# A change to a kernel

A Trainium2 kernel in Tile. Each change is traced through the code before it is run; then its result is given, and at the end why.

## The inputs

The reference program's inputs, by name, type and shape:

~~~text
x: float32 [6250, 128]
src: int32 [106250]
dst: int32 [106250]
edge_weight: float32 [106250]
L0_gnn_W1l: float32 [128, 128]
L0_gnn_b1l: float32 [128]
L0_gnn_W1r: float32 [128, 128]
L0_gnn_W2l: float32 [128, 128]
L0_gnn_b2l: float32 [128]
L0_gnn_W2r: float32 [128, 128]
L1_gnn_W_conv: float32 [128, 64]
L1_gnn_b_conv: float32 [64]
L1_gnn_W_lin: float32 [64, 128]
L1_gnn_b_lin: float32 [128]
L2_gnn_W1: float32 [128, 128]
L2_gnn_b1: float32 [128]
L2_gnn_W2: float32 [128, 128]
L2_gnn_b2: float32 [128]
L3_gnn_batch_ptr: int32 [11]
L3_gnn_W: float32 [3, 4, 128, 128]
L3_gnn_bias: float32 [3, 128]
L3_gnn_gamma: float32 [3, 128]
L3_gnn_beta: float32 [3, 128]
~~~

## The kernel

This version passes the check below. Parts that the changes do not touch are left out, as marked.

~~~python
from contextlib import ExitStack
import concourse.bass as bass
import concourse.tile as tile
from concourse import mybir
from concourse._compat import with_exitstack
from concourse.bass import ds
from concourse.masks import make_identity
F32 = mybir.dt.float32
BF16 = mybir.dt.bfloat16
FR = mybir.dt.float32r
U8 = mybir.dt.uint8
F16 = mybir.dt.float16
# ... lines 13 to 20 left out
P = 128
N = 6250
E = 106250
D = 128
DH = 64
NW = -(-N // P)
# ... lines 27 to 30 left out
J = 48
CW = 512
WPC = CW // P
RUNS = [(6, 4), (3, 3), (4, 4)]
SHAPE = [n for count, n in RUNS for _ in range(count)]
START = [sum(SHAPE[:c]) for c in range(len(SHAPE))]
NC = len(SHAPE)
KD = 17
# ... lines 39 to 41 left out
NEAR = 3
ND = 9
GW = range(START[ND], NW)
NG = len(GW)
PAIRS = [slice(w, min(w + 2, NW)) for w in GW[::2]]
KX = 2
KG = KD + KX
G_ROOM = P + KX * P // KD
RPP = -(-(ROWS + P + KX * P // KD + 1) // P)
L = RPP * KD
SLOTS, LOADS, STEP, HOTS, GROUP = 30, 12, 2, 5, 4
GROUPS = -(-KG // HOTS)
F_KEY, F_DST = 0, KD + 2 * J
F_CELL, F_LOW, F_W = F_DST + KD, F_DST + 2 * KD, F_DST + 3 * KD
# ... lines 56 to 66 left out
BASE = [START[c] * P * NW * P for c in range(NC)] + [NW * P * NW * P]
# ... lines 68 to 76 left out
def load_weights(nc, a, const, work, ps, ident, tags):
# ... lines 78 to 84 left out
    def transposed(name, ap):
        raw = work.tile([P, P], F32, name="raw", tag=tags[0])
        nc.scalar.dma_start(raw[:], ap)
        pt = ps.tile([P, P], F32, name="pt", tag=tags[1])
# ... lines 89 to 115 left out
def kernel_body(ctx: ExitStack, tc: tile.TileContext, a: dict, out: bass.AP):
    nc = tc.nc
    top = ctx.enter_context(tc.tile_pool(name="top", bufs=1))
    dram = ctx.enter_context(tc.tile_pool(name="dram", bufs=1, space=DRAM))
    ident = top.tile([P, P], F32, name="ident")
# ... lines 121 to 143 left out
    with tc.tile_pool(name="setup", bufs=1) as setup, \
            tc.tile_pool(name="ps_setup", bufs=2, space=PSUM) as ps:
# ... lines 146 to 190 left out
        dst = setup.tile([P, L + 2 * J], F32, name="dst")
# ... lines 192 to 206 left out
        nc.vector.tensor_reduce(dmin[:], by_row(dst[:, main]), AX.X, ALU.min)
        nc.vector.tensor_reduce(dmax[:], by_row(dst[:, main]), AX.X, ALU.max)
# ... lines 209 to 223 left out
        clow = setup.tile([P, NG], F32, name="clow")
        nc.gpsimd.iota(clow[:], pattern=[[P, NG]], base=GW[0] * P, channel_multiplier=0,
                       allow_small_or_imprecise_dtypes=True)
        ctop = setup.tile([P, NG], F32, name="ctop")
# ... lines 228 to 232 left out
        nc.vector.tensor_scalar(wor[:], row[:], -1.0, float(P * RPP + 1), op0=ALU.mult, op1=ALU.add)
        def rows(t):
            return t[:].unsqueeze(1).to_broadcast([P, NG, RPP])
        def regions(t):
            return t[:].unsqueeze(2).to_broadcast([P, NG, RPP])
        meets = setup.tile([P, NG, RPP], F32, name="meets")
        m2 = setup.tile([P, NG, RPP], F32, name="m2")
        ends = setup.tile([P, 2 * NG + 1], F32, name="ends")
# ... lines 241 to 244 left out
        nc.vector.tensor_reduce(ends[:, :NG], m2[:], AX.X, ALU.max)
        nc.vector.tensor_mul(m2[:], meets[:], rows(row))
        nc.vector.tensor_reduce(ends[:, NG:2 * NG], m2[:], AX.X, ALU.max)
        nc.vector.tensor_reduce(ends[:, 2 * NG:], odd[:, 0:5], AX.X, ALU.max)
        n = 2 * NG + 1
        et = ps.tile([P, P], F32, name="et")
        nc.tensor.transpose(et[:n, :], ends[:], ident[:])
# ... lines 252 to 254 left out
        nc.tensor.matmul(eb[:, :n], most[:].to_broadcast([n, P]), ident[:n, :n], start=True, stop=True)
        nc.vector.tensor_scalar(first[:], eb[:, :NG], -1.0, float(P * RPP), op0=ALU.mult, op1=ALU.add)
        nc.vector.tensor_scalar_min(first[:], first[:], float(ROWS))
        span = setup.tile([P, NG], F32, name="span")
        nc.vector.tensor_sub(span[:], eb[:, NG:2 * NG], first[:])
        nc.vector.tensor_scalar(span[:], span[:], float(G_ROOM), None, op0=ALU.is_gt)
        nc.vector.tensor_reduce(odd[:, 5:6], span[:], AX.X, ALU.max)
        nc.vector.tensor_tensor(odd[:, 5:6], odd[:, 5:6], eb[:, 2 * NG:n], op=ALU.max)
# ... lines 263 to 265 left out
    with tc.If(go == 1) as fork:
        usual_way(tc, a, out, dram, ident, part, first, keys, recs, edges, counts, weights, fills, empty)
    with fork.Else():
        general_way(tc, a, out, dram, ident, part)
@with_exitstack
def usual_way(ctx, tc, a, out, dram, ident, part, first, keys, recs, edges, counts, weights, fills, empty):
    nc = tc.nc
    const = ctx.enter_context(tc.tile_pool(name="const", bufs=1))
    tabs = ctx.enter_context(tc.tile_pool(name="tabs", bufs=1))
    work = ctx.enter_context(tc.tile_pool(name="work", bufs=2))
    ps_acc = ctx.enter_context(tc.tile_pool(name="ps_acc", bufs=2, space=PSUM))
    ps = ctx.enter_context(tc.tile_pool(name="ps", bufs=4, space=PSUM))
    ident8 = const.tile([P, P], U8, name="ident8")
    nc.vector.tensor_copy(ident8[:], ident[:])
# ... lines 280 to 282 left out
    eps = const.tile([P, 1], F32, name="eps")
    nc.vector.memset(eps[:], LN_EPS)
# ... lines 285 to 291 left out
    nc.vector.tensor_add(stacked[:], ident[:, :DH], ident[:, DH:])
    wt = load_weights(nc, a, early, work, ps, ident, ("y", "pp"))
    def new(name, n, d=D):
        return work.tile([P, n, d], F32, name=name, tag=name)
    def table(name, room, dt=F32):
        return tabs.tile([P, NW, D], dt, name=name, tag=f"room{room}")
    STEPS = 7
    def columns_room(tag):
        room = tabs.tile([P, NW // STEPS, STEPS * CW], U8, name="slots", tag=tag)
        while True:
            for i in range(NW // STEPS):
                yield room[:, i]
    def split(hi, lo, x):
        nc.scalar.copy(hi, x)
        nc.vector.tensor_sub(lo, x, hi.bitcast(F32))
    def bank():
        return ps.tile([P, CW], F32, name="pp", tag="pp")
    def turned(x, d=D):
        n = x.shape[1]
        pt = bank()
        for j in range(n):
            nc.tensor.transpose(pt[:d, j * P:(j + 1) * P], x[:, j, :], ident[:])
        t = work.tile([P, CW], F32, name="xT", tag="xT")
        nc.scalar.copy(t[:d, :n * P], pt[:d, :n * P])
        return t[:d]
    def times(n, xt, w, d=D):
        pm = bank()
        for j in range(n):
            nc.tensor.matmul(pm[:, j * d:(j + 1) * d], xt[:, j * P:(j + 1) * P], w, start=True, stop=True)
# ... lines 321 to 323 left out
    def per_feature(b, n):
        return b[:].unsqueeze(1).to_broadcast([P, n, b.shape[1]])
    def norm(dst, y):
        n = y.shape[1]
        st = work.tile([P, WPC, 6], F32, name="st")
        mv = work.tile([P, WPC, 2], F32, name="mv")
        for j in range(n):
            nc.vector.bn_stats(st[:, j, :], y[:, j, :])
            nc.vector.bn_aggr(mv[:, j, :], st[:, j, :])
        rs = work.tile([P, WPC], F32, name="rs")
        nc.scalar.activation(rs[:, :n], mv[:, :n, 1], AF.Sqrt, bias=eps[:, 0:1])
        nc.vector.reciprocal(rs[:, :n], rs[:, :n])
        for j in range(n):
            nc.vector.tensor_scalar(dst[:, j, :], y[:, j, :], mv[:, j, 0:1], rs[:, j:j + 1],
                                    op0=ALU.subtract, op1=ALU.mult)
    def columns(t, c, mat, dt, step, s0):
        cw, s1 = width(c), min(s0 + step, NW)
# ... lines 341 to 348 left out
    def accumulator():
        return ps_acc.tile([P, CW], F32, name="acc")
    def counted_sum(pool, c, parts, turns, own=False, wide_bufs=3, slots=None, since=0, until=NW, also=None):
        cw, acc, todo, t = width(c), accumulator(), [], None
        step = STEPS
        for s in range(since, until):
            r = (s - since) % step
            if r == 0:
                t = next(slots) if slots is not None else pool.tile([P, step * CW], U8, name="cols", tag="cols")
                t = columns(t, c, counts, U8, min(step, until - s), s)
                if own:
                    for j, w in enumerate(windows_of(c)):
                        if s <= w < min(s + step, until):
                            loop = t[:, (w - s) * cw + j * P:(w - s) * cw + (j + 1) * P]
                            nc.vector.tensor_tensor(loop, loop, ident8[:], op=ALU.add)
            if not todo:
                n, engine = turns[0]
                turns.append(turns.pop(0))
                wide = pool.tile([P, n * CW], FR, name=f"wide{engine}", tag=f"wide{engine}", bufs=wide_bufs)
                n = min(n, step - r, until - s)
                copy = nc.vector.tensor_copy if engine == "v" else nc.scalar.copy
                copy(wide[:, :n * cw], t[:, r * cw:(r + n) * cw])
                todo = [wide[:, i * cw:(i + 1) * cw] for i in range(n)]
            cols = todo.pop(0)
            for into, of_block, begin, end in [(acc, parts, since, until)] + ([also] if also else []):
# ... lines 374 to 379 left out
        return acc
    def sums_room():
        return work.tile([P, CW], F32, name="agg", tag="agg")
    def evicted(acc, cw, more=None):
        if more is not None:
            nc.vector.tensor_add(more[:, :cw], acc[:, :cw], more[:, :cw])
            return more
        t = sums_room()
        nc.scalar.copy(t[:, :cw], acc[:, :cw])
        return t
    scattered = {}
    kept = ctx.enter_context(tc.tile_pool(name="kept", bufs=1))
# ... lines 392 to 401 left out
    def both(hi, lo):
        return lambda s: [hi[:, s, :], lo[:, s, :]]
    KNOWN, AHEAD = START[ND], 8
    halves = {c: dram.tile([P, width(c)], F32, name=f"half{c}") for c in range(1, NC)}
    early_parts = {c: dram.tile([P, width(c)], F32, name=f"early{c}") for c in range(AHEAD)}
# ... lines 407 to 409 left out
    def fetched_sums(part):
        t = sums_room()
        nc.scalar.dma_start(t[:, :part.shape[1]], part[:])
        return t
    def mean_conv(c, acc, wl, more=None):
        n, ws = of(c)
        po = times(n, evicted(acc, width(c), more), wl)
        y = new("y", n)
        nc.vector.tensor_tensor(y[:], po, per_node(invdeg, ws, D), op=ALU.mult)
        return y
    def plus_product(y, x, w, bias):
        n = y.shape[1]
        nc.vector.tensor_add(y[:], y[:], times(n, turned(x), w))
        nc.vector.tensor_add(y[:], y[:], per_feature(bias, n))
# ... lines 424 to 428 left out
    def scatter(mat, dt, vals, i):
# ... lines 430 to 432 left out
        for k in range(KD):
            ins = nc.gpsimd.indirect_dma_start(
                out=mat[:], out_offset=bass.IndirectOffsetOnAxis(ap=celli[:, i, k:k + 1], axis=0),
                in_=vals[:, i, k:k + 1], in_offset=None,
                bounds_check=mat.shape[0] - 1, oob_is_err=False).ins
# ... lines 438 to 443 left out
            mine.append(in_line(ins))
            yield ins
        queue.append(mine[-1])
    class Paced:
        PRODUCTS, GROUP, FIRST = 3.4, 8, 80
# ... lines 449 to 456 left out
        def product(self, ins, n):
            self.products += n
            if self.todo and self.products >= self.begun * self.PRODUCTS:
                self.begun += self.GROUP
                self.some(self.GROUP, ins)
# ... lines 462 to 465 left out
    t0hi, t0lo, t1lo = table("t00", 0, FR), table("t01", 1, FR), table("t11", 3, FR)
    x = table("x", 2)
    load_nodes(nc.scalar, x, slice(0, NW))
    with tc.tile_pool(name="counted", bufs=2) as counted, tc.tile_pool(name="cells", bufs=1) as cells, \
            tc.tile_pool(name="hots", bufs=2) as hots, \
            tc.tile_pool(name="ps_half", bufs=1, space=PSUM) as ps_half, \
            tc.tile_pool(name="ps_deg", bufs=1, space=PSUM) as ps_deg:
# ... lines 473 to 484 left out
        def cell(i, m):
            c0, c1 = chunks_near(i)[0], chunks_near(i)[-1]
            dst, source = m[:, F_DST:F_DST + KD], m[:, F_CELL:F_CELL + KD]
            mine = m[:, F_KEY + J:F_KEY + J + KD].unsqueeze(2).to_broadcast([P, KD, J])
            same = hots.tile([P, KD, J], BF16, name="same", bufs=1)
            before = hots.tile([P, KD, J], BF16, name="before", bufs=1)
            f1 = work.tile([P, KD], F32, name="f1")
            f2 = work.tile([P, KD], F32, name="f2")
            f3 = work.tile([P, KD], F32, name="f3")
            low = work.tile([P, KD], I32, name="low")
# ... lines 495 to 501 left out
            nc.vector.tensor_reduce(f1[:], same[:], AX.X, ALU.add)
            nc.vector.tensor_scalar_add(cval[:, i, :], f1[:], 1.0)
            nc.vector.scalar_tensor_tensor(f2[:], source, float(width(c0)), dst, op0=ALU.mult, op1=ALU.add)
            nc.vector.tensor_sub(f2[:], f2[:], m[:, F_LOW:F_LOW + KD])
            nc.vector.tensor_scalar_add(f2[:], f2[:], float(BASE[c0] - START[c0] * P))
            if c0 < c1:
                turn, step = START[c1] * P, BASE[c1] - BASE[c0] - (START[c1] - START[c0]) * P
                f4 = work.tile([P, KD], F32, name="f4")
                if width(c0) == width(c1):
                    nc.vector.tensor_scalar(f4[:], dst, float(turn), float(step), op0=ALU.is_ge, op1=ALU.mult)
                else:
                    f5 = work.tile([P, KD], F32, name="f5")
                    nc.vector.tensor_scalar(f5[:], source, float(width(c1) - width(c0)), float(step),
                                            op0=ALU.mult, op1=ALU.add)
                    nc.vector.scalar_tensor_tensor(f4[:], dst, float(turn), f5[:], op0=ALU.is_ge, op1=ALU.mult)
                nc.vector.tensor_add(f2[:], f2[:], f4[:])
            if (i + 1) * P > ROWS:
                nc.vector.scalar_tensor_tensor(f3[:], dst, float(NOWHERE), f3[:], op0=ALU.is_ge, op1=ALU.add)
            nc.vector.scalar_tensor_tensor(celli[:, i, :], f3[:], FAR, f2[:], op0=ALU.mult, op1=ALU.max)
            nc.vector.tensor_copy(low[:], m[:, F_LOW:F_LOW + KD])
            nc.vector.tensor_tensor(celli[:, i, :], celli[:, i, :], low[:], op=ALU.bitwise_or)
            nc.vector.tensor_scalar_add(dloc[:], dst, -float(near(i)[0] * P))
            if i in dense:
                ew = hots.tile([P, KD, J], F32, name="ew", bufs=1)
                nc.vector.tensor_tensor(ew[:], same[:], beside(m[:, F_W + 1:F_W + 1 + KD]), op=ALU.mult)
                nc.vector.tensor_reduce(f1[:], ew[:], AX.X, ALU.add)
# ... lines 528 to 536 left out
        def degrees(i):
            acc = ps_deg.tile([4, NEAR * P], F32, name="pd")
            dloc, lw = degs.pop(i)
            for k in range(KD):
                oh = hots.tile([P, NEAR * P], BF16, name="oh", bufs=8)
                nc.vector.tensor_scalar(oh[:], iota[:], dloc[:, k:k + 1], None, op0=ALU.is_equal)
                nc.tensor.matmul(acc[:], lw[:, k, :], oh[:], start=k == 0, stop=k == KD - 1)
            t = cells.tile([4, NEAR * P], F32, name="degT")
            nc.scalar.copy(t[:], acc[:])
            pt = bank()
            for j in range(NEAR):
                nc.tensor.transpose(pt[:, 4 * j:4 * j + 4], t[:, j * P:(j + 1) * P], ident[:4, :4])
            here = sums_deg[:, near(i)[0]:near(i)[-1] + 1, :]
            nc.vector.tensor_add(here, here, pt[:, :4 * NEAR].rearrange("p (n d) -> p n d", d=4))
        def norms(c):
            n, ws = of(c)
            g = sums_deg[:, ws, :]
            h = work.tile([P, WPC], F32, name="degh")
            h2 = work.tile([P, WPC], F32, name="degh2")
            nc.vector.tensor_scalar_max(h[:, :n], g[:, :, 3], 1.0)
            nc.vector.reciprocal(invdeg[:, ws], h[:, :n])
            nc.vector.tensor_scalar_add(h[:, :n], g[:, :, 3], 1.0)
            nc.scalar.activation(h[:, :n], h[:, :n], AF.Sqrt)
            nc.vector.reciprocal(dinv[:, ws], h[:, :n])
# ... lines 561 to 563 left out
            nc.scalar.activation(h[:, :n], h[:, :n], AF.Sqrt)
            nc.vector.reciprocal(h[:, :n], h[:, :n])
            nc.vector.scalar_tensor_tensor(dinvw[:, ws], h2[:, :n], 0.0, h[:, :n], op0=ALU.is_gt, op1=ALU.mult)
# ... lines 567 to 569 left out
        def fetch_chunk(c):
            fetched.update((i, fetch(i)) for i in fresh(c, seen))
            seen.update(fetched)
        def count_cells(c):
            for i in fresh(c, counted_blocks):
                cell(i, fetched.pop(i))
                for _ in scatter(counts, U8, cval, i):
                    pass
                counted_blocks.add(i)
# ... lines 579 to 586 left out
        t1hi = table("t10", 2, FR)
# ... lines 588 to 590 left out
        for c in range(NC):
# ... lines 592 to 600 left out
            if c > 0:
                also = ps_half.tile([P, CW], F32, name="half"), both(t1hi, t1lo), 0, START[c]
            acc = counted_sum(counted, c, both(t0hi, t0lo), [(2, "s")], slots=slots, also=also)
            if c > 0:
                nc.scalar.dma_start(halves[c][:], evicted(also[0], width(c))[:, :width(c)])
            x = new("h", n)
            nc.vector.tensor_add(x[:], t0hi[:, ws].bitcast(F32), t0lo[:, ws].bitcast(F32))
            y = mean_conv(c, acc, wt["w1l"][:])
            plus_product(y, x[:], wt["w1r"][:], wt["b1l"])
# ... lines 610 to 612 left out
            plus_product(x, h[:], wt["w2r"][:], wt["b2l"])
            nc.scalar.dma_start(bases[c][:], x[:])
            for e in range(2 * (c - ND + 1), 2 * (c - ND + 2)):
                if 0 <= e < AHEAD:
                    half = fetched_sums(halves[e]) if e > 0 else None
                    acc = counted_sum(counted, e, both(t1hi, t1lo), [(2, "s")], slots=slots,
                                      since=START[e], until=KNOWN)
                    nc.scalar.dma_start(early_parts[e][:], evicted(acc, width(e), half)[:, :width(e)])
# ... lines 621 to 624 left out
    gsrc = kept.tile([P, NG, KG], I32, name="gsrc")
    gdst = kept.tile([P, NG, KG], F32, name="gdst")
    gwgt = kept.tile([P, NG, KG], F32, name="gwgt")
    at = kept.tile([P, NG, 1 + KX], I32, name="gat")
    for i, w in enumerate(GW):
        begin = first[:, i:i + 1]
        nc.vector.tensor_scalar_add(at[:, i, 0:1], begin, part[:, 0:1])
        more = work.tile([P, 1], F32, name="more")
        nc.vector.tensor_scalar(more[:], begin, float(P), float(KD), op0=ALU.add, op1=ALU.mult)
        for j in range(KX):
            nc.vector.tensor_scalar(at[:, i, 1 + j:2 + j], more[:], part[:, 0:1], float(j * P),
                                    op0=ALU.add, op1=ALU.add)
    def gathered_edges(i, behind):
        m = kept.tile([P, NR], F32, name="gm", bufs=2)
        e = kept.tile([P, KX, 3], F32, name="ge", bufs=2)
        for t, table_of, j in [(m[:], recs, 0)] + [(e[:, j, :], edges, 1 + j) for j in range(KX)]:
            queue.append(in_line(nc.gpsimd.indirect_dma_start(
# ... lines 642 to 644 left out
        for ins in (nc.vector.tensor_scalar_add(gdst[:, i, :KD], m[:, R_DST:R_DST + KD], low),
                    nc.vector.tensor_copy(gsrc[:, i, :KD], m[:, R_CELL:R_CELL + KD]),
                    nc.vector.tensor_copy(gwgt[:, i, :KD], m[:, R_W:R_W + KD]),
                    nc.vector.tensor_scalar_add(gdst[:, i, KD:], e[:, :, 0], low),
                    nc.vector.tensor_copy(gsrc[:, i, KD:], e[:, :, 1]),
                    nc.vector.tensor_copy(gwgt[:, i, KD:], e[:, :, 2])):
            tc.add_manual_dep(ins.ins, behind.name, ORDER, reason="nothing waits for a fetch")
    wt |= load_hop_weights(nc, a, ctx.enter_context(tc.tile_pool(name="const2", bufs=1)))
    nc.vector.tensor_copy(wt["wk"][:, 12], ident[:])
    turns = [(2, "v"), (2, "s"), (2, "v"), (1, "s")]
    xr = tabs.tile([P, NW, D], F32, name="xr", tag="xr")
    with tc.tile_pool(name="counted2", bufs=2) as counted:
        t2 = table("t2", 0, FR)
        slots = columns_room("room1")
        for c in range(NC):
            n, ws = of(c)
            nc.scalar.dma_start(xr[:, ws], bases[c][:])
            half = fetched_sums(early_parts[c] if c < AHEAD else halves[c])
            acc = counted_sum(counted, c, both(t1hi, t1lo), turns, slots=slots,
                              since=KNOWN if c < AHEAD else START[c])
            y = mean_conv(c, acc, wt["w2l"][:], half)
            nc.vector.tensor_add(y[:], y[:], xr[:, ws])
            norm(xr[:, ws], y)
            pm = times(n, turned(xr[:, ws]), wt["wconv"][:], DH)
            u = new("u", n, DH)
            nc.vector.tensor_tensor(u[:], pm, per_node(dinv, ws, DH), op=ALU.mult)
            split(t2[:, ws, :DH], t2[:, ws, DH:], u[:])
        def sym_conv(c, sums, bias, d=D):
            n, ws = of(c)
            r = new("y", n, d)
            nc.vector.tensor_tensor(r[:], sums, per_node(dinv, ws, d), op=ALU.mult)
            nc.vector.tensor_add(r[:], r[:], per_feature(bias, n))
            return r
        def next_parts(c, hi, lo, x):
            n, ws = of(c)
            u = new("u", n)
            nc.vector.tensor_tensor(u[:], x, per_node(dinv, ws, D), op=ALU.mult)
            split(hi[:, ws], lo[:, ws], u[:])
        def summed(c, parts, w):
            return times(SHAPE[c], evicted(counted_sum(counted, c, parts, turns, own=True), width(c)), w)
        t3 = table("t30", 2, FR), table("t31", 3, FR)
        for c in range(NC):
            n, ws = of(c)
            agg = evicted(counted_sum(counted, c, lambda s: [t2[:, s, :]], turns, own=True,
                                      slots=slots), width(c))
            pr = bank()
            for j in range(n):
                nc.tensor.matmul(pr[:, j * DH:(j + 1) * DH], agg[:, j * P:(j + 1) * P], stacked[:],
                                 start=True, stop=True)
            r = sym_conv(c, pr[:, :n * DH].rearrange("p (n d) -> p n d", d=DH), wt["bconv"], DH)
            nc.vector.tensor_scalar_max(r[:], r[:], 0.0)
            po = times(n, turned(r, DH), wt["wlin"][:])
            y = new("h", n)
            nc.vector.tensor_tensor(y[:], po, per_feature(wt["blin"], n), op=ALU.add)
            nc.vector.tensor_add(y[:], y[:], xr[:, ws])
            norm(xr[:, ws], y)
            next_parts(c, *t3, xr[:, ws])
        t4 = table("t40", 0, FR), table("t41", 1, FR)
        for c in range(NC):
            n, ws = of(c)
            r = sym_conv(c, summed(c, both(*t3), wt["g1"][:]), wt["gb1"])
            nc.vector.tensor_scalar_max(r[:], r[:], 0.0)
            next_parts(c, *t4, r[:])
        hop_out, hid = table("hop", 2), table("hid", 3)
        residual = dram.tile([P, NW, D], F32, name="residual")
        stored = [dram.tile([P * NW, D], F32, name=f"stored{i}") for i in range(2)]
        def store(ws, i, t):
            nc.scalar.dma_start(stored[i].rearrange("(p w) d -> p w d", p=P)[:, ws, :], t[:, ws])
        paced.rest()
        LATE = NC - -(-NG // 2)
        for c in range(NC):
            n, ws = of(c)
            r = sym_conv(c, summed(c, both(*t4), wt["g2"][:]), wt["gb2"])
            nc.vector.tensor_add(r[:], r[:], xr[:, ws])
            norm(xr[:, ws], r)
            nc.scalar.dma_start(residual[:, ws, :], xr[:, ws])
            po = times(n, turned(xr[:, ws]), wt["wk"][:, 0])
            nc.vector.tensor_tensor(hid[:, ws], xr[:, ws], per_feature(wt["bias0"], n), op=ALU.add)
            nc.vector.tensor_add(hid[:, ws], hid[:, ws], po)
            last = nc.vector.tensor_tensor(hop_out[:, ws], xr[:, ws], per_node(dinvw, ws, D), op=ALU.mult)
            store(ws, 0, hop_out)
            for i in range(2 * (c - LATE), 2 * (c - LATE) + 2):
                if 0 <= i < NG:
                    gathered_edges(i, last.ins)
    early_pool.__exit__(None, None, None)
    ohs = ctx.enter_context(tc.tile_pool(name="ohs", bufs=3))
# ... lines 731 to 755 stand in the diff
                pm, m = bank(), min(2, n - b)
# ... lines 757 to 810 stand in the diff
                while self.begun and self.begun[0][0] is None:
                    self.begun.pop(0)
                while self.ends and len(self.begun) < 2:
                    self.begun.append([self.ends.pop(0), self.clock])
                idle = True
                for one in self.begun:
                    if one[0] and one[1] <= self.clock:
                        spent, wait = next(one[0], (0.0, None))
                        self.clock += spent
# ... lines 820 to 830 stand in the diff
                    in_offset=bass.IndirectOffsetOnAxis(ap=gsrc[:, i, k:k + 1], axis=0))
                self.pool += self.PACE
                self.lands.append(self.pool + self.LAND)
                self.asked += 1
        def slot(self, g):
            return (self.h * NG * KG + g) % SLOTS
        def hot(self, g):
            i, q = divmod(g % (NG * GROUPS), GROUPS)
            ks = slice(q * HOTS, min((q + 1) * HOTS, KG))
            m = ks.stop - ks.start
            oh = ohs.tile([P, HOTS, P], FR, name="oh")
# ... lines 842 to 880 stand in the diff
                self.turn()
                self.clock += 0.1
        def hop(self, h):
            for c in range(ND):
                cw, acc, t = width(c), accumulator(), None
                for s in range(NW):
                    self.wait(lambda: (h - 1, s) in self.when)
                    if s % STEP == 0:
                        t = columns(weighed[self.loads % 2][:, self.loads // 2 % (LOADS // 2), :], c, weights, F32, STEP, s)
                        self.loads += 1
                    nc.tensor.matmul(acc[:, :cw], tables[h][:, s, :], t[:, s % STEP * cw:(s % STEP + 1) * cw],
                                     start=s == 0, stop=s == NW - 1)
                    self.clock += self.DENSE * cw / CW
                    self.turn()
# ... lines 895 to 901 stand in the diff
        stream.wait(lambda: stream.h == 9 and not stream.ends and not any(one[0] for one in stream.begun))
def edge_rows(ap):
    return ap[J:J + P * G_RPP * K].rearrange("(p r k) -> p r k", p=P, k=K)
@with_exitstack
def general_way(ctx, tc, a, out, top_dram, ident, part):
    nc = tc.nc
    const = ctx.enter_context(tc.tile_pool(name="g_const", bufs=1))
    msgs = ctx.enter_context(tc.tile_pool(name="g_msgs", bufs=16))
    hots = ctx.enter_context(tc.tile_pool(name="g_hots", bufs=8))
    work = ctx.enter_context(tc.tile_pool(name="g_work", bufs=3))
    loop = ctx.enter_context(tc.tile_pool(name="g_loop", bufs=2))
    ps_sum = ctx.enter_context(tc.tile_pool(name="g_ps_sum", bufs=2, space=PSUM))
    ps_deg = ctx.enter_context(tc.tile_pool(name="g_ps_deg", bufs=1, space=PSUM))
    ps_t = ctx.enter_context(tc.tile_pool(name="g_ps_t", bufs=2, space=PSUM))
    ps_mm = ctx.enter_context(tc.tile_pool(name="g_ps_mm", bufs=2, space=PSUM))
    dram = ctx.enter_context(tc.tile_pool(name="g_dram", bufs=2, space=DRAM))
    iota = const.tile([P, P], F32, name="iota")
    nc.gpsimd.iota(iota[:], pattern=[[1, P]], base=0, channel_multiplier=0,
                   allow_small_or_imprecise_dtypes=True)
    wlow = const.tile([P, NW], F32, name="wlow")
    nc.gpsimd.iota(wlow[:], pattern=[[P, NW]], base=0, channel_multiplier=0,
                   allow_small_or_imprecise_dtypes=True)
    eps = const.tile([P, 1], F32, name="eps")
    nc.vector.memset(eps[:], LN_EPS)
    first = const.tile([P, NW], F32, name="first")
    npass = const.tile([P, 1], I32, name="npass")
    recs = dram.tile([P * G_RPP, G_NF * K], F32, name="g_recs", bufs=1)
    with tc.tile_pool(name="g_setup", bufs=1) as setup:
        src_sb = setup.tile([P, G_RPP, K], I32, name="src_sb")
        dst_sb = setup.tile([P, G_RPP, K], I32, name="dst_sb")
        rec = setup.tile([P, G_RPP, G_NF, K], F32, name="rec")
        nc.sync.dma_start(dst_sb[:], edge_rows(a["dst"]))
        nc.scalar.dma_start(src_sb[:], edge_rows(a["src"]))
        nc.sync.dma_start(rec[:, :, 2, :], edge_rows(a["edge_weight"]))
        nc.vector.tensor_copy(rec[:, :, 1, :], dst_sb[:])
        nc.scalar.copy(rec[:, :, 0, :], src_sb[:])
        nc.vector.memset(rec[:, :, 3, :], 1.0)
        nc.sync.dma_start(recs.rearrange("(p r) c -> p (r c)", p=P),
                          rec.rearrange("p r f k -> p (r f k)"))
        dmin = setup.tile([P, G_RPP], F32, name="dmin")
        dmax = setup.tile([P, G_RPP], F32, name="dmax")
        nc.vector.tensor_reduce(dmin[:], rec[:, :, 1, :], AX.X, ALU.min)
        nc.vector.tensor_reduce(dmax[:], rec[:, :, 1, :], AX.X, ALU.max)
        wtop = setup.tile([P, NW], F32, name="wtop")
        nc.vector.tensor_scalar_add(wtop[:], wlow[:], float(P))
        row = setup.tile([P, G_RPP], F32, name="row")
        nc.gpsimd.iota(row[:], pattern=[[1, G_RPP]], base=1, channel_multiplier=G_RPP,
                       allow_small_or_imprecise_dtypes=True)
        wor = setup.tile([P, G_RPP], F32, name="wor")
        nc.vector.tensor_scalar(wor[:], row[:], -1.0, float(P * G_RPP + 1), op0=ALU.mult, op1=ALU.add)
# ... lines 952 to 965 left out
        et = ps_t.tile([P, P], F32, name="pt")
        nc.tensor.transpose(et[:2 * NW, :], ends[:], ident[:])
# ... lines 968 to 970 left out
        nc.tensor.matmul(eb[:, :2 * NW], top[:].to_broadcast([2 * NW, P]), ident[:2 * NW, :2 * NW],
                         start=True, stop=True)
        nc.vector.tensor_scalar(first[:], eb[:, :NW], -1.0, float(P * G_RPP), op0=ALU.mult, op1=ALU.add)
# ... lines 974 to 979 left out
        nc.vector.tensor_scalar(mosti[:], most[:], 1.0, float(P - 1), op0=ALU.max, op1=ALU.add)
# ... lines 981 to 986 left out
    wt = load_weights(nc, a, const, work, ps_t, ident, ("m0", "pt"))
    wt |= load_hop_weights(nc, a, const)
    wk = wt["wk"]
    xr = const.tile([P, NW, D], F32, name="xr")
    hid = const.tile([P, NW, D], F32, name="hid")
# ... lines 992 to 999 left out
    def chunks(pt, pd, table, d, src, dl, rec, weighted, begun):
        for k in range(K):
# ... lines 1002 to 1005 left out
            oh = hots.tile([P, P], F32, name="oh")
            if weighted:
                nc.vector.tensor_scalar(oh[:], iota[:], dl[:, k:k + 1], rec[:, 2, k:k + 1],
                                        op0=ALU.is_equal, op1=ALU.mult)
            else:
                nc.vector.tensor_scalar(oh[:], iota[:], dl[:, k:k + 1], None, op0=ALU.is_equal)
            s, e = k == 0 and not begun, k == K - 1
            nc.tensor.matmul(pt, oh[:], m[:], start=s, stop=e)
            if pd is not None:
                nc.tensor.matmul(pd, oh[:], rec[:, 2:4, k], start=s, stop=e)
    def edge_sum(table, d, after, weighted=False, degrees=False):
# ... lines 1017 to 1021 left out
        with tc.For_i(0, passes):
            nc.vector.tensor_scalar(rows[:], rows[:], float(P), float(G_ROWS), op0=ALU.add, op1=ALU.min)
            with tc.For_i(0, NW) as w:
# ... lines 1025 to 1035 left out
                nc.vector.tensor_scalar(dl[:], rec[:, 1, :], low[:, 0:1], None, op0=ALU.subtract)
                pt = ps_sum.tile([P, D], F32, name="ps")
                pd = ps_deg.tile([P, 2], F32, name="pd") if degrees else None
                chunks(pt[:, :d], pd[:] if degrees else None, table, d, src, dl, rec, weighted, False)
                here = more[:, ds(w, 1), :d].rearrange("p o d -> p (o d)")
                nc.vector.tensor_add(here, here, pt[:, :d])
# ... lines 1042 to 1046 left out
    def turned(x, d=D):
        pt = ps_t.tile([P, P], F32, name="pt")
        nc.tensor.transpose(pt[:d, :], x, ident[:])
        t = work.tile([P, P], F32, name="xT", bufs=4)
        nc.scalar.copy(t[:d, :], pt[:d, :])
        return t[:d, :]
    def times(*pairs, d=D):
        pm = ps_mm.tile([P, D], F32, name="pm")
        for i, (xt, w) in enumerate(pairs):
            nc.tensor.matmul(pm[:, :d], xt, w, start=i == 0, stop=i == len(pairs) - 1)
        return pm[:, :d]
    def scaled(dst, x, col):
        nc.scalar.activation(dst, x, AF.Copy, scale=col)
    def inv_sqrt(dst, x, bias=0.0):
        root = work.tile([P, 1], F32, name="root")
        nc.scalar.activation(root[:], x, AF.Sqrt, bias=bias)
        nc.vector.reciprocal(dst, root[:])
    def norm(dst, y):
        st = work.tile([P, 6], F32, name="st")
        nc.vector.bn_stats(st[:], y)
        mv = work.tile([P, 2], F32, name="mv")
        nc.vector.bn_aggr(mv[:], st[:])
        rs = work.tile([P, 1], F32, name="rs")
        inv_sqrt(rs[:], mv[:, 1:2], eps[:, 0:1])
        nc.vector.tensor_scalar(dst, y, mv[:, 0:1], rs[:, 0:1], op0=ALU.subtract, op1=ALU.mult)
    def table(d=D):
        return dram.tile([NW * P, d], F32, name=f"table{d}")
    def store(t, w, x):
        nc.sync.dma_start(t[w * P:(w + 1) * P, :], x)
    def new(name, d=D):
        return work.tile([P, d], F32, name=name)
    def mean_conv(w, sums, wl, wr, bias, x):
        m = new("m0")
        scaled(m[:], sums, invdeg[:, w:w + 1])
        po = times((turned(m[:]), wl[:]), (turned(x), wr[:]))
        y = new("y0")
        nc.vector.tensor_add(y[:], po, bias[:])
        return y
    def after_0a(w, sums, degs):
# ... lines 1086 to 1088 left out
        nc.vector.reciprocal(invdeg[:, one], cnt[:, 0:1])
# ... lines 1090 to 1096 left out
        y = mean_conv(w, sums, wt["w1l"], wt["w1r"], wt["b1l"], xr[:, w])
        nc.vector.tensor_scalar_max(hid[:, w], y[:], 0.0)
        store(t0, w, hid[:, w])
    def after_0b(w, sums, _):
        y = mean_conv(w, sums, wt["w2l"], wt["w2r"], wt["b2l"], hid[:, w])
        nc.vector.tensor_add(y[:], y[:], xr[:, w])
        norm(xr[:, w], y[:])
        scaled(hid[:, w, :DH], times((turned(xr[:, w]), wt["wconv"][:]), d=DH), dinv[:, w:w + 1])
        store(t1, w, hid[:, w, :DH])
    def sym_conv(w, sums, bias, d=D):
        s = new("s1", d)
        nc.vector.tensor_add(s[:], sums, hid[:, w, :d])
        r = new("r1", d)
        nc.vector.scalar_tensor_tensor(r[:], s[:], dinv[:, w:w + 1], bias[:], op0=ALU.mult, op1=ALU.add)
        return r
    def after_1(w, sums, _):
        r = sym_conv(w, sums, wt["bconv"], DH)
        nc.vector.tensor_scalar_max(r[:], r[:], 0.0)
        po = times((turned(r[:], DH), wt["wlin"][:]))
        y = new("y1")
        nc.vector.tensor_add(y[:], po, wt["blin"][:])
        nc.vector.tensor_add(y[:], y[:], xr[:, w])
        norm(xr[:, w], y[:])
        scaled(hid[:, w], times((turned(xr[:, w]), wt["g1"][:])), dinv[:, w:w + 1])
        store(t2, w, hid[:, w])
    def after_2a(w, sums, _):
        r = sym_conv(w, sums, wt["gb1"])
        nc.vector.tensor_scalar_max(r[:], r[:], 0.0)
        scaled(hid[:, w], times((turned(r[:]), wt["g2"][:])), dinv[:, w:w + 1])
        store(t3, w, hid[:, w])
    def layer_start(w, l, h):
        po = times((turned(h), wk[:, 4 * l]))
        nc.vector.tensor_add(hid[:, w], h, wt[f"bias{l}"][:])
        nc.vector.tensor_add(hid[:, w], hid[:, w], po)
        u = new("u")
        scaled(u[:], h, dinvw[:, w:w + 1])
        store(hop_out, w, u[:])
    def after_2b(w, sums, _):
        r = sym_conv(w, sums, wt["gb2"])
        nc.vector.tensor_add(r[:], r[:], xr[:, w])
        norm(xr[:, w], r[:])
        layer_start(w, 0, xr[:, w])
    def after_3(l, k):
        def after(w, sums, _):
            xk = new("xk")
            scaled(xk[:], sums, dinvw[:, w:w + 1])
            po = times((turned(xk[:]), wk[:, 4 * l + k]))
            nc.vector.tensor_add(hid[:, w], hid[:, w], po)
            if k < 3:
                u = new("u")
                scaled(u[:], xk[:], dinvw[:, w:w + 1])
                store(hop_out, w, u[:])
                return
            h = new("h3")
            norm(h[:], hid[:, w])
            nc.vector.tensor_mul(h[:], h[:], wt[f"gamma{l}"][:])
            nc.vector.tensor_add(h[:], h[:], wt[f"beta{l}"][:])
# ... lines 1154 to 1159 left out
            norm(o[:], h[:])
# ... lines 1161 to 1179 left out
_INS = [
    "x", "src", "dst", "edge_weight",
# ... lines 1182 to 1186 left out
_FILL = {"src": 0, "dst": NOWHERE, "edge_weight": 0}
def kernel(**inputs):
    import concourse.bacc as bacc
    import numpy as np
    from concourse.bass_utils import run_bass_kernel_spmd
    nc = bacc.Bacc("TRN2", target_bir_lowering=False, num_devices=1)
    arrays, args = {}, {}
    for name in _INS:
# ... lines 1195 to 1198 left out
        args[name] = nc.dram_tensor(f"in_{name}", v.shape, mybir.dt.from_np(v.dtype), kind="ExternalInput").ap()
# ... lines 1200 to 1204 left out
~~~

## The check

Each version is built for the chip and then run in the instruction-level simulator with its race detector on. The run must end, and the outputs must be finite and agree with the reference within bounds. A version can fail by a data race, a semaphore race, a deadlock, NaN or inf, wrong values, a read of memory that it has not written, or a refusal by the build. The simulator fills memory that was never written with NaN and refuses most reads of bytes that still belong to an earlier tile. Tile gives a tile its slot at its first write; tiles of one tag take their slots in the order in which the code first writes them, while other ready work may be reordered; a deadlock over slots is found when the kernel is built.

## Change 1, to the kernel above

~~~diff
--- before.py
+++ after.py
@@ -731,25 +731,55 @@
     ps_g = ctx.enter_context(tc.tile_pool(name="ps_g", bufs=2, space=PSUM))
     fetched_rows = ohs.tile([P, SLOTS, D], F32, name="rows", bufs=1)
     weighed = [tabs.tile([P, LOADS // 2, STEP * CW], F32, name="weighed", tag=tag) for tag in ("room1", "xr")]
+    def turned_slowly(x, now):
+        n = x.shape[1]
+        pt = bank()
+        for j in range(n):
+            nc.tensor.transpose(pt[:, j * P:(j + 1) * P], x[:, j, :], ident[:])
+        yield n * now.TURN, 0.6
+        xt = work.tile([P, CW], F32, name="xT", tag="xT")
+        nc.scalar.copy(xt[:, :n * P], pt[:, :n * P])
+        yield 0.0, 1.2
+        return xt
+    def norm_slowly(dst, y, now):
+        n = y.shape[1]
+        st = work.tile([P, WPC, 6], F32, name="st")
+        mv = work.tile([P, WPC, 2], F32, name="mv")
+        for j in range(n):
+            nc.vector.bn_stats(st[:, j, :], y[:, j, :])
+            nc.vector.bn_aggr(mv[:, j, :], st[:, j, :])
+            yield 0.0, 0.7
+        rs = work.tile([P, WPC], F32, name="rs")
+        nc.scalar.activation(rs[:, :n], mv[:, :n, 1], AF.Sqrt, bias=eps[:, 0:1])
+        yield 0.0, 0.7
+        nc.vector.reciprocal(rs[:, :n], rs[:, :n])
+        for j in range(n):
+            nc.vector.tensor_scalar(dst[:, j, :], y[:, j, :], mv[:, j, 0:1], rs[:, j:j + 1],
+                                    op0=ALU.subtract, op1=ALU.mult)
+            yield 0.0, 0.6
     def hop_end(h, ws, acc, t, now, gathered):
         l, k = h // 3, h % 3 + 1
         n = ws.stop - ws.start
+        step = 0.4 + 0.2 * n
+        yield 0.0, 0.6
         y = new("y", n)
         if gathered:
             sums, part_sums = new("h", n), new("u", n)
             halves = acc[:, :n * 2 * D].rearrange("p (n d) -> p n d", d=2 * D)
             nc.scalar.copy(part_sums[:], halves[:, :, :D])
+            yield 0.0, 0.8
             nc.vector.tensor_add(sums[:], part_sums[:], halves[:, :, D:])
+            yield 0.0, step
             if k < 3:
                 nc.vector.tensor_tensor(t[:, ws], sums[:], per_node(dinvw2, ws, D), op=ALU.mult)
-                store(ws, (h + 1) % 2, t)
-                now.done(h, ws, 5.0)
-            yield 0.0, 5.5
-            agg = turned(sums[:])
-            yield n * now.SMALL, 4.0
+                now.done(h, ws, 1.5)
+                yield 0.0, step
+                now.store(h, ws, t)
+            agg = yield from turned_slowly(sums, now)
         else:
-            agg = evicted(acc, n * P)
-            yield 0.0, 4.0
+            agg = sums_room()
+            nc.scalar.copy(agg[:, :n * P], acc[:, :n * P])
+            yield 0.0, 1.4
         if k < 3 and not gathered:
             i = 4 * l + k
             for b in range(0, n, 2):
@@ -757,54 +787,68 @@
                 for j in range(m):
                     nc.tensor.matmul(pm[:, j * 2 * D:(j + 1) * 2 * D], agg[:, (b + j) * P:(b + j + 1) * P],
                                      wt["wk"][:, i::12 - i, :], start=True, stop=True)
+                yield m * now.WIDE, 0.6
                 pm = pm[:, :m * 2 * D].rearrange("p (n d) -> p n d", d=2 * D)
                 bs = slice(ws.start + b, ws.start + b + m)
                 nc.vector.tensor_tensor(t[:, bs], pm[:, :, D:], per_node(dinvw2, bs, D), op=ALU.mult)
+                now.done(h, bs, 1.5)
                 nc.vector.tensor_tensor(y[:, b:b + m], pm[:, :, :D], per_node(dinvw, bs, D), op=ALU.mult)
-            store(ws, (h + 1) % 2, t)
-            now.done(h, ws, 5.0 + n * now.WIDE)
+                yield 0.0, 1.2
+            now.store(h, ws, t)
             nc.vector.tensor_add(hid[:, ws], hid[:, ws], y[:])
-            yield n * now.WIDE, 0.0
             return
         po = times(n, agg, wt["wk"][:, 4 * l + k])
+        yield n * now.SMALL, 0.6
         nc.vector.tensor_tensor(y[:], po, per_node(dinvw, ws, D), op=ALU.mult)
+        yield 0.0, step
         nc.vector.tensor_add(hid[:, ws], hid[:, ws], y[:])
         if k < 3:
-            yield n * now.SMALL, 0.0
             return
-        x = ohs.tile([P, n, D], F32, name="x", bufs=2)
-        norm(x, hid[:, ws])
-        nc.vector.tensor_tensor(x[:], x[:], per_feature(wt[f"gamma{l}"], n), op=ALU.mult)
-        nc.vector.tensor_tensor(x[:], x[:], per_feature(wt[f"beta{l}"], n), op=ALU.add)
-        nc.vector.tensor_scalar_max(x[:], x[:], 0.0)
+        yield 0.0, step
         if h == 8:
             nc.scalar.dma_start(y[:], residual[:, ws, :])
+        x = ohs.tile([P, n, D], F32, name="x", bufs=2)
+        yield from norm_slowly(x, hid[:, ws], now)
+        nc.vector.tensor_tensor(x[:], x[:], per_feature(wt[f"gamma{l}"], n), op=ALU.mult)
+        yield 0.0, step
+        nc.vector.tensor_tensor(x[:], x[:], per_feature(wt[f"beta{l}"], n), op=ALU.add)
+        yield 0.0, step
+        nc.vector.tensor_scalar_max(x[:], x[:], 0.0)
+        yield 0.0, step
+        if h == 8:
             nc.vector.tensor_add(x[:], x[:], y[:])
+            yield 0.0, step
             o = new("u", n)
-            norm(o, x)
+            yield from norm_slowly(o, x, now)
             for j, w in enumerate(range(ws.start, ws.stop)):
                 rows = P if w < NW - 1 else LAST
                 nc.scalar.dma_start(out[w * P:w * P + rows, :], o[:rows, j, :])
             return
         nc.vector.tensor_tensor(t[:, ws], x[:], per_node(dinvw, ws, D), op=ALU.mult)
-        store(ws, (h + 1) % 2, t)
-        now.done(h, ws, 11.0)
-        yield n * now.SMALL, 10.0
-        xt = turned(x[:])
-        yield n * now.SMALL, 5.0
+        now.done(h, ws, 1.5)
+        yield 0.0, step
+        now.store(h, ws, t)
+        xt = yield from turned_slowly(x, now)
         po = times(n, xt, wt["wk"][:, 4 * (l + 1)])
+        yield n * now.SMALL, 0.6
         nc.vector.tensor_tensor(hid[:, ws], x[:], per_feature(wt[f"bias{l + 1}"], n), op=ALU.add)
+        yield 0.0, step
         nc.vector.tensor_add(hid[:, ws], hid[:, ws], po)
-        yield n * now.SMALL, 0.0
     class Stream:
-        DENSE, GATHERED, SMALL, WIDE, PACE, LAND, AHEAD = 0.86, 0.12, 0.29, 0.45, 1.26, 7.0, SLOTS - 4
+        DENSE, GATHERED, TURN, SMALL, WIDE = 0.86, 0.13, 0.1, 0.25, 0.45
+        PACE, LAND, READY, AHEAD = 1.26, 4.5, 2.5, SLOTS - 2
         def __init__(self):
             self.clock = self.pool = 0.0
             self.ends, self.begun = [], []
             self.when = {(-1, w): 0.0 for w in range(NW)}
-            self.h, self.asked, self.taken, self.loads, self.lands = 0, 0, 0, 0, []
+            self.stored = dict(self.when)
+            self.h, self.asked, self.prepared, self.taken, self.loads = 0, 0, 0, 0, 0
+            self.lands, self.ready = [], []
         def done(self, h, ws, lag):
             self.when.update({(h, w): self.clock + lag for w in range(ws.start, ws.stop)})
+        def store(self, h, ws, t):
+            store(ws, (h + 1) % 2, t)
+            self.stored.update({(h, w): self.clock + 4.0 for w in range(ws.start, ws.stop)})
         def work(self):
             idle = False
             while not idle:
@@ -820,11 +864,11 @@
                         one[:] = (one[0], self.clock + wait) if wait is not None else (None, 0.0)
                         idle = False
         def ask(self):
-            while self.asked < NG * KG and self.asked < self.taken + self.AHEAD:
+            while self.asked < NG * KG and self.asked < self.prepared + self.AHEAD:
                 if self.asked == 0:
-                    if any((self.h - 1, w) not in self.when for w in range(NW)):
+                    if any((self.h - 1, w) not in self.stored for w in range(NW)):
                         return
-                    self.pool = max(self.pool, 4.0 + max(self.when[self.h - 1, w] for w in range(NW)))
+                    self.pool = max(self.pool, max(self.stored[self.h - 1, w] for w in range(NW)))
                 i, k = divmod(self.asked, KG)
                 nc.gpsimd.indirect_dma_start(
                     out=fetched_rows[:, self.slot(self.asked), :], out_offset=None, in_=stored[self.h % 2][:],
@@ -842,39 +886,43 @@
             nc.vector.tensor_tensor(oh[:, :m, :], iota[:, :P].unsqueeze(1).to_broadcast([P, m, P]),
                                     gdst[:, i, ks].unsqueeze(2).to_broadcast([P, m, P]), op=ALU.is_equal)
             return oh
+        def prepare(self):
+            i, k = divmod(self.prepared, KG)
+            if k % HOTS == 0:
+                g = (self.h * NG + i) * GROUPS + k // HOTS
+                self.oh = self.oh_next if g else self.hot(0)
+                self.oh_next = self.hot(g + 1) if g + 1 < 9 * NG * GROUPS else None
+            x = fetched_rows[:, self.slot(self.prepared), :]
+            w = gwgt[:, i, k:k + 1]
+            if self.prepared % GROUP == 0:
+                self.both = ohs.tile([P, GROUP, 2 * D], FR, name="both", bufs=4)
+            both = self.both[:, self.prepared % GROUP, :]
+            nc.scalar.activation(both[:, :D], x, AF.Copy, scale=w)
+            nc.vector.scalar_tensor_tensor(both[:, D:], x, w, both[:, :D].bitcast(F32),
+                                           op0=ALU.mult, op1=ALU.subtract)
+            self.ready.append((max(self.lands.pop(0), self.clock) + self.READY, self.oh[:, k % HOTS, :], both))
+            self.prepared += 1
         def take(self):
             i, k = divmod(self.taken, KG)
             if k == 0 and i % 2 == 0:
                 self.acc = ps_g.tile([P, CW], F32, name="gacc")
-            if k % HOTS == 0:
-                g = (self.h * NG + i) * GROUPS + k // HOTS
-                self.oh = self.oh_next if g else self.hot(0)
-                self.oh_next = self.hot(g + 1) if g + 1 < 9 * NG * GROUPS else None
-            x = fetched_rows[:, self.slot(self.taken), :]
-            w = gwgt[:, i, k:k + 1]
-            if self.taken % GROUP == 0:
-                self.both = ohs.tile([P, GROUP, 2 * D], FR, name="both", bufs=4)
-            both = self.both[:, self.taken % GROUP, :]
-            nc.scalar.activation(both[:, :D], x, AF.Copy, scale=w)
-            nc.vector.scalar_tensor_tensor(both[:, D:], x, w, both[:, :D].bitcast(F32),
-                                           op0=ALU.mult, op1=ALU.subtract)
+            _, oh, both = self.ready.pop(0)
             j = i % 2
-            nc.tensor.matmul(self.acc[:, j * 2 * D:(j + 1) * 2 * D], self.oh[:, k % HOTS, :], both,
-                             start=k == 0, stop=k == KG - 1)
-            self.lands.pop(0)
+            nc.tensor.matmul(self.acc[:, j * 2 * D:(j + 1) * 2 * D], oh, both, start=k == 0, stop=k == KG - 1)
             self.taken += 1
             self.clock += self.GATHERED
             if k == KG - 1 and GW[i] == PAIRS[i // 2].stop - 1:
                 self.ends.append(hop_end(self.h, PAIRS[i // 2], self.acc, tables[self.h + 1], self, True))
             if self.taken == NG * KG:
-                self.h, self.asked, self.taken = self.h + 1, 0, 0
+                self.h, self.asked, self.prepared, self.taken = self.h + 1, 0, 0, 0
         def turn(self):
             if self.h < 9:
                 self.ask()
             while self.lands and self.lands[0] <= self.clock:
+                self.prepare()
+                self.ask()
+            while self.ready and self.ready[0][0] <= self.clock:
                 self.take()
-                if self.h < 9:
-                    self.ask()
             self.work()
         def wait(self, ready):
             while not ready():
@@ -895,7 +943,7 @@
                 self.ends.append(hop_end(h, of(c)[1], acc, tables[h + 1], self, False))
     tables = {0: hop_out}
     stream = Stream()
-    with tc.manual_schedule(engines={mybir.EngineType.PE}):
+    with tc.manual_schedule(engines={mybir.EngineType.PE, mybir.EngineType.Activation, mybir.EngineType.DVE}):
         for h in range(9):
             tables[h + 1] = table("hop", 2 - 2 * ((h + 1) % 2))
             stream.hop(h)
~~~

### Trace

1. Hunks in order.
 - Two generators are added, `turned_slowly` (tags `pp`, `xT`) and `norm_slowly` (tags `st`, `mv`, `rs`).
 - `hop_end` yields far more often. It uses `y`, `h`, `u`, `agg`, `x`, `pp`, reads `acc`, and writes `t` and `hid`.
 - `Stream` gains `stored`, `prepared` and `ready`; `AHEAD` goes from 26 to 28.
 - `ask` gates on `stored` and `prepared`.
 - The old `take` is split into `prepare` (`oh`, `both`, ACT and DVE work) and `take` (PE matmul).
 - `manual_schedule` now covers PE, Activation and DVE.

2. Sizes. SHAPE is 6 chunks of 4, 3 of 3 and 4 of 4, so NW=49, START[9]=33 and NG=16. KG=19, so NG*KG=304. GROUPS=4, with one-hot groups of 5, 5, 5, 4. No new tag or PSUM pool appears. PSUM stays at ps_acc 2 + ps 4 + ps_g 2 = 8 banks, provided the earlier pools are closed, as their `with` blocks show.

3. Row ring. Is a fetched row overwritten before it is weighed? `slot` is `(h*304+g)%30`, and `asked < prepared + 28`. First trip: prepared=0, slots 0 to 27 are asked. After one `prepare`, slot 28 is asked. Slot 0 is asked again as g=30, only after prepared is at least 3, so row 0's two readers (`nc.scalar.activation` and `scalar_tensor_tensor`) stand earlier in the code. Tile then orders the DMA write behind those reads. At the hop boundary 304%30=4, so hop 1 starts at slot 4, with hop 0 entirely prepared. The move from `taken` to `prepared` is sound because the matmul reads `both`, not the row.

4. Counters at the last trip. At prepared=304, asked is 304 and lands is empty. `take` resets the counters only at taken=304, when `ready` is also empty. The `ask` inside the prepare loop has no `h < 9` test, but that loop needs a landed item, so h is below 9 there. After h becomes 9 the guarded call is skipped. The reset of `prepared` to 0 makes `both` start a fresh tile each hop.

5. Does a gather read DRAM rows not yet stored? `ask` with asked=0 requires every `(self.h - 1, w) in self.stored`, and `stored` is updated after `store(...)` is emitted. For h=0, `dict(self.when)` holds the -1 keys and the rows were stored earlier by `store(ws, 0, hop_out)`. Tile sees write, then read. For `stored[(h+1)%2]`, the previous readers are gathers of hop h-1. A dense end of hop h exists only after `self.wait((h-1, s) in self.when)` for all 49 windows, gathered ones included, so those gathers were all taken.

6. Table reads before writes. `now.done(h, bs, 1.5)` in the wide branch follows the `t[:, bs]` write. In the gathered and k==3 branches `done` also follows the write. The wait tests membership, and the dense matmul comes later in the code, so a read-after-write dependency exists. `tables[h+1]` shares a room with `tables[h-1]`. The last store of `tables[h-1]` precedes gather h-1, which precedes the end of hop h. The room is free without a later instruction. `tables[self.h+1]` also exists, since gather h+1 needs the last dense end of hop h, run inside hop(h+1) after that table is made.

7. Slots with two interleaved generators. `while self.ends and len(self.begun) < 2` and popping only from the front keep at most two alive. Each holds one `y`, one `h`, one `agg` or `xT`, one `x`, and one set of `st/mv/rs`; all have two buffers. `u`: `part_sums` has its last read in the `sums` add, before `o` is first written, so each generator holds one. `pp`: `turned_slowly` holds one bank across a yield and `times` holds one, never both at once, so two of four are in use. The wide loop consumes `pm` before the next `bank()`. These counts leave a free slot at every first write.

8. Accumulators. The `acc` eviction comes after `yield 0.0, 0.6`. A third accumulator is opened only after a full further chunk: 49 × 0.86 = 42 of clock (about 32 for three-window chunks). A generator's waits add up to roughly 10 to 25, and a gathered pair takes 38 × 1.26 = 48. About two ends arrive per 45, and two run at once. The backlog does not reach a whole chunk, so the eviction is emitted first. `gacc` likewise.

9. One-hots are the narrow case: bufs=3. When group g begins, `oh_next = self.hot(g + 1)` needs the slot of g-2. Are matmuls of g-2 still untaken? `ready` holds items for 2.5 plus the turn granularity. Normal turn: 0.86+0.13, pace 1.26, so the lands covered are about (2.5+1+1)/1.26 = 3 to 4. Group g-1 has 5 items, or 4 after the last group, so g-2 is consumed. `both` has 4 × 4 = 16 places and is far from full.

10. Correction to step 9 for heavy turns: `work` may add 0.9 or 1.0 per PE yield, and two generators could make two adjacent turns of about 2 to 3 each, giving (2.5+4 to 5)/1.26 = 5 to 6 items. Then the one-hot could be written before the last matmul of g-2 in code order. That alone is no cycle: PE runs on independently, and the overdue take needs only its earlier `both`. A cycle also needs a PE instruction between them that depends on DVE work after that one-hot, such as a transpose of `sums` or `x`, and that carries its own wait. The coincidence needs a boundary too. It stays possible and is not shown to happen.

11. Order of `hid`. The k==3 end rewrites `hid[:, ws]` late, after `done`. Could the next hop's add for the same `ws` overtake it? The dense chunk recurs a whole hop later, and the gathered pair recurs eight pairs later, with FIFO starts. No overtaking follows. For h==8, `nc.scalar.dma_start(y[:], residual...)` follows the `hid` add that reads `y`; Tile holds it back as a write after read, and the add of `y` follows the DMA.

12. Engine legality: ACT and DVE read PSUM and write SBUF; gathers stay on GPSIMD with DRAM and SBUF only. The ACT copy of `halves[:, :, :D]` and the DVE add with one PSUM input obey the one-PSUM-input rule in the Trainium skill's page "PSUM — Partial Sum Buffer". `turned_slowly` passes whole tiles, and `times` slices them with `[:, ...]`, so shapes match. Transposes share a bank without accumulation and go in PE order.

13. Weighing. The riskiest new access is the `oh` slot under DVE order with delayed takes: a build deadlock if many heavy turns coincide. It is closed in the ordinary case by the 2.5 READY lag against the 5-item group and by PE's independence. All other checks closed on printed lines. The forecast is a pass, with deadlock as the main residual.

Verdict before the run: it passes the check (chance of passing: 77 in 100).

### Result

The version passed the check. It also gave the right result on a Trainium2 chip.

## Why change 1 passed

A near version produced NaN or inf:

~~~text
NonfiniteError: stored1_19058 has 1408 nan elements, 8.59375% of the runs that the gather moves
~~~

From that version to this one:

~~~diff
--- before.py
+++ after.py
@@ -775,5 +775,5 @@
                 now.done(h, ws, 1.5)
                 yield 0.0, step
-                store(ws, (h + 1) % 2, t)
+                now.store(h, ws, t)
             agg = yield from turned_slowly(sums, now)
         else:
@@ -795,5 +795,5 @@
                 nc.vector.tensor_tensor(y[:, b:b + m], pm[:, :, :D], per_node(dinvw, bs, D), op=ALU.mult)
                 yield 0.0, 1.2
-            store(ws, (h + 1) % 2, t)
+            now.store(h, ws, t)
             nc.vector.tensor_add(hid[:, ws], hid[:, ws], y[:])
             return
@@ -828,5 +828,5 @@
         now.done(h, ws, 1.5)
         yield 0.0, step
-        store(ws, (h + 1) % 2, t)
+        now.store(h, ws, t)
         xt = yield from turned_slowly(x, now)
         po = times(n, xt, wt["wk"][:, 4 * (l + 1)])
@@ -842,8 +842,12 @@
             self.ends, self.begun = [], []
             self.when = {(-1, w): 0.0 for w in range(NW)}
+            self.stored = dict(self.when)
             self.h, self.asked, self.prepared, self.taken, self.loads = 0, 0, 0, 0, 0
             self.lands, self.ready = [], []
         def done(self, h, ws, lag):
             self.when.update({(h, w): self.clock + lag for w in range(ws.start, ws.stop)})
+        def store(self, h, ws, t):
+            store(ws, (h + 1) % 2, t)
+            self.stored.update({(h, w): self.clock + 4.0 for w in range(ws.start, ws.stop)})
         def work(self):
             idle = False
@@ -863,7 +867,7 @@
             while self.asked < NG * KG and self.asked < self.prepared + self.AHEAD:
                 if self.asked == 0:
-                    if any((self.h - 1, w) not in self.when for w in range(NW)):
+                    if any((self.h - 1, w) not in self.stored for w in range(NW)):
                         return
-                    self.pool = max(self.pool, 5.0 + max(self.when[self.h - 1, w] for w in range(NW)))
+                    self.pool = max(self.pool, max(self.stored[self.h - 1, w] for w in range(NW)))
                 i, k = divmod(self.asked, KG)
                 nc.gpsimd.indirect_dma_start(
~~~

The easiest break is the gather overtaking the stores. `hop_end` now calls `now.done(h, ws, 1.5)`, yields, and only then stores to DRAM; in the wide branch `done` even marks each `bs` before the single store. The kernel before the change called `store(ws, (h + 1) % 2, t)` first and `now.done` after it, so one dictionary served both uses.

`when` still fits the dense matmuls, which read the SBUF table already written. The gather reads `stored[self.h % 2]`, so it needs `stored`. `Stream.store` updates that dictionary after emitting the DMA, and `ask` returns while any `(self.h - 1, w)` is missing. The gather then stands after all 49 windows' stores in the code, and Tile orders it behind them.

The near version tested `when`. Its message fits: one gather moves 128 × 128 = 16384 elements, and 1408 is 8.59375% of that, 11 rows. NaN in `stored1` points to its first use, the hop 1 gather, likely emitted before a hop 0 store in one of those windows; the message names no pair. The deciding rule, from the code and Tile's order: a read traced before a write does not wait for it.

The trace in hindsight. The forecast was right. Step 5 decided it: `stored` is updated after `store(...)` is emitted, and `ask` requires all 49 keys. Step 13 ranked the `oh` slot as riskiest, while the near run points to the access of step 5.

Step 8 is false in "waits add up to roughly 10 to 25": a dense end with k<3 sums to 0.6 + 1.4 + 2 × 1.8 = 5.6, and a gathered pair with k<3 to 6.2; the shorter waits only help its conclusion.

Steps 8 to 10 rest on estimated turn lengths. The pass settles the doubt of step 10 for this build: the one-hot ring gave no deadlock.

To carry over. When a change puts a yield between the line that marks a result ready and the DMA that stores it to DRAM, check that each gather is emitted on a mark set after the store, not on the mark for the SBUF copy.
